# Condition-mixed tokens through a top-two mixture of experts with residual add

A Trainium2 kernel in raw Bass, and a series of changes to it. Each change is traced through the code, then its result is given.

The tensor engine loops over `NTILE` tiles of 128 tokens: `product` mixes each tile by its condition, while gate logits, top-two choices, slot ranks and token lists are computed group by group, four tiles to a group. The vector engine turns tokens, chooses experts and prepares the lists, the scalar engine evacuates the mixed rows and forms high halves, and the sync and Pool queues move weights and rows. During that loop expert 0's weights pass through the four `chunk` buffers and are split into `w_hi` and `w_lo`, so that `EARLY` tiles of expert 0 can begin before the full schedule is known. Later tiles follow the tables that `schedule` builds, gather their rows, and add their halved, rectified results into `out` by accumulating scatters. Semaphores counted in program order tie the engines together, and `Chain` makes the vector engine wait for each instruction passed to it before it goes on.

## The inputs

The reference program's inputs, by name, type and shape:

~~~text
x: float32 [64, 64, 1024]
itok_B_0_15: int32 [64]
L0_cond_weights: float32 [16, 64, 64]
L0_ffn_W_gate: float32 [1024, 8]
L0_ffn_b_gate: float32 [8]
L0_ffn_W_e: float32 [8, 1024, 1024]
L0_ffn_b_e: float32 [8, 1024]
~~~

## The kernel

This version passes the check below. Parts that the changes do not touch are left out, as marked.

~~~python
from contextlib import ExitStack
import numpy as np
import concourse.bass as bass
from concourse import mybir
from concourse.alu_op_type import AluOpType as ALU
P = 128
F32, F32R, BF16 = mybir.dt.float32, mybir.dt.float32r, mybir.dt.bfloat16
I32, U32, F16 = mybir.dt.int32, mybir.dt.uint32, mybir.dt.float16
ACTF = mybir.ActivationFunctionType
AX = mybir.AxisListType
BANK = 512
class Chain:
    def __init__(self, eng, sem):
        self.eng, self.sem, self.n = eng, sem, 0
    def __call__(self, ins):
        self.n += 1
        ins.then_inc(self.sem, 1)
        self.eng.wait_ge(self.sem, self.n)
def build(nc, x, itok, cond_w, gate_w, gate_b, exp_w, exp_b, out, y_dram, table):
    B, C, D = x.shape
    NCOND = cond_w.shape[0]
    E, _, H = exp_w.shape
    TOK = B * C
    PAIR = P // C
    KD = D // P
    NH = H // BANK
    NTILE = TOK // P
    G = 4
    NG = NTILE // G
    EARLY = 7
    FIRST = 3
    TPE = TOK // P
    NT = 2 * TOK // P + E - 1 + EARLY
    NL = NT + 7
    COLS = E * TPE
    Q = 4
    R = P // Q
    DQ = D // Q
    NB = D // R
    WARM = 40
    LAND = 16 * E
    RUN = G * P
    W = P // 2
    KR = RUN // W
    RAW = 4
    HALF = RAW * H
    SURE = 2 * TOK // P
    OS = 4
# ... lines 49 to 54 left out
    with ExitStack() as ctx:
        def sb(name, shape, dt=F32):
            return ctx.enter_context(nc.sbuf_tensor(name, shape, dt))
        def pb(name, shape, dt=F32):
            return ctx.enter_context(nc.psum_tensor(name, shape, dt))
        def sem(name):
            return ctx.enter_context(nc.semaphore(name))
        with ExitStack() as lent:
            def lend(name, shape, dt=F32):
                return lent.enter_context(nc.sbuf_tensor(name, shape, dt))
# ... lines 65 to 67 left out
        with ExitStack() as lent:
# ... lines 69 to 71 left out
            LT = lend("LT", [P, P])
# ... lines 73 to 120 left out
        before = raw[:, 2, G * P + P:G * P + P + P // 2].bitcast(BF16)
        ones = raw[:, 2, G * P + P + P // 2:G * P + 2 * P].bitcast(BF16)
        spare = bias[:, 0:COLS]
        count_i = bias[:, COLS:COLS + P].bitcast(I32)
        zero = bias[0:1, H:2 * H]
        chunk = [raw[:, 0, :], raw[:, 1, :], bias[:, 0:H], bias[:, H:2 * H]]
        fetched = [raw[:, 0, :], raw[:, 1, :]]
        early_t = bias[:, H:2 * H]
        taken = [G * P + 2 * P]
        def small(n):
            at = taken[0]
            taken[0] += n
            assert taken[0] <= H
            return raw[:, 2, at:at + n]
        rev = small(E)
        rev_i = small(E).bitcast(I32)
        top = small(Q)
# ... lines 138 to 151 left out
        words = idx_all[:, :, :].rearrange("p a c -> p (a c)").bitcast(F32)
        used = [0]
        def word(n, parts=P):
            at = used[0]
            used[0] += n
            return words[0:parts, at:at + n]
        sorted8 = word(Q * E).rearrange("p (g e) -> p g e", g=Q)
        each_e = word(E)
        found8 = word(Q * E).bitcast(U32).rearrange("p (g e) -> p g e", g=Q)
        oh = word(2 * Q * E).rearrange("p (r g e) -> p r g e", r=2, g=Q)
        picked = word(2 * Q * E).rearrange("p (r g e) -> p r g e", r=2, g=Q)
        ge_at = words[0:1, used[0]:used[0] + NL * (E - 1)]
        cond = word(B, parts=1).bitcast(I32)
        ge = ge_at.rearrange("p (t e) -> p t e", t=NL)
        assert used[0] - B + NL * (E - 1) <= COLS * Q
# ... lines 167 to 173 left out
        psG = pb("psG", [P, BANK])
        psR = pb("psR", [P, BANK])
        ranks_at, sums_at = slice(0, Q * E), slice(2 * Q * E, 3 * Q * E)
        psX = pb("psX", [P, BANK])
        psL = pb("psL", [P, BANK])
        total_at, from_at = slice(Q * E, Q * E + E), slice(0, Q)
        s_xin = [sem(f"s_xin{i}") for i in range(2 * G)]
        s_xout = [sem(f"s_xout{i}") for i in range(G)]
        s_yout = [sem(f"s_yout{i}") for i in range(G)]
        s_raw0 = [sem(f"s_raw0{i}") for i in range(RAW)]
        s_raw = [sem(f"s_raw{i}") for i in range(RAW)]
        s_copy = [sem(f"s_copy{i}") for i in range(2)]
        s_sc = [sem(f"s_sc{i}") for i in range(NG)]
        s_first = [sem(f"s_first{i}") for i in range(EARLY)]
        s_yx = [sem(f"s_yx{i}") for i in range(2)]
        s_from = sem("s_from")
        s_run, s_fill2, s_list = sem("s_run"), sem("s_fill2"), sem("s_list")
# ... lines 191 to 194 left out
        s_wg, s_g, s_LT, s_u = sem("s_wg"), sem("s_g"), sem("s_LT"), sem("s_u")
        s_mask, s_rank, s_rr, s_sched = sem("s_mask"), sem("s_rank"), sem("s_rr"), sem("s_sched")
        s_hi, s_split, s_bias = sem("s_hi"), sem("s_split"), sem("s_bias")
        s_to, s_pad, s_same = sem("s_to"), sem("s_pad"), sem("s_same")
        s_zt, s_ahi, s_alo, s_mm = sem("s_zt"), sem("s_ahi"), sem("s_alo"), sem("s_mm")
        s_bo, s_out, s_add = sem("s_bo"), sem("s_out"), sem("s_add")
        s_tab, s_idx, s_ixg, s_ixs, s_sp, s_step = (
            sem("s_tab"), sem("s_idx"), sem("s_ixg"), sem("s_ixs"), sem("s_sp"), sem("s_step"))
        STORES = range(NTILE - G, NTILE)
        left = range(0, NTILE - G, 2)
        SPLITS = {5: 0, 7: 1, 10: 2, 13: 3, 16: 4, 19: 5, 23: 6, 26: 7}
        GATE = {G * g + 5: g for g in range(NG - 1)}
        GATE2 = {G * g + 6: g for g in range(NG - 1)}
        UNSTACK = {G * g + 7: g for g in range(NG - 1)}
        RANKS = {G * g + 9: g for g in range(NG - 2)}
        FILL = {G * g + 11: g for g in range(NG - 2)}
        LIST = {G * g + 12: g for g in range(NG - 3)}
        READS = {G * t + 15: t for t in range(G)}
        FROM = {G * t + 19: t for t in range(G)}
        HIGH = G * G * P
        X = 2 * G
        def x_at(s):
            return rows[:, s, :] if s < G else more_x[:, s - G, :]
        def tile(i, c):
            return i * 4 + c, i * 2 + c // 2, c % 4
        def turns(t):
            n, half, m = t
            return half - (2 if m % 2 else 3)
        def out_of(t):
            n, half, m = t
            return o_first[:, n, :] if isinstance(n, int) and n < FIRST else o_sb[m]
        def guard(eng):
            n = eng.value_load(tiles_n[0:1, 0:1], min_val=SURE, max_val=NT)
            def there(t, do):
                with eng.If(n > t):
                    do()
            return there
        def always(t, do):
            do()
        with nc.Block() as block:
            @block.sync
            def _(sp):
                def load(n):
                    sp.dma_start(x_at(n % X), x_rows[n * P:(n + 1) * P, :]).then_inc(s_xin[n % X], 16)
                def store(n):
                    sp.wait_ge(s_xin[n % X], n // X * 16 + 16)
                    sp.dma_start(out[n * P:(n + 1) * P, :], x_at(n % X)).then_inc(s_xout[n % G], 16)
                def read_first(t):
                    sp.wait_ge(s_sc[t], LAND)
                    for q in range(Q):
                        sp.dma_start(first[q * R:(q + 1) * R, t, :], slots_by[:, t, :]).then_inc(s_first[t], 16)
                at = [sp.alloc_register(f"start{e}") for e in range(E)]
                def table_out(g):
# ... lines 248 to 257 left out
                def load_bias(e):
                    sp.dma_start(bias[:, bass.ds((e % 2) * H, H)],
                                 exp_b[bass.ds(e, 1), :].rearrange("o h -> (o h)").partition_broadcast(P)
                                 ).then_inc(s_bias, 16)
                def load_chunk(e, k):
                    sp.dma_start(raw[:, k % RAW, :], w_rows[bass.ds(e * D + k * P, P), :]).then_inc(s_raw[k % RAW], 16)
                def copy(c):
                    if c >= 2:
                        sp.wait_ge(s_copy[c % 2], c // 2 * 16)
                    at = slice(left[c] * P, (left[c] + 2) * P)
                    sp.dma_start(out[at, :].rearrange("(o r) d -> r o d", o=2),
                                 x_rows[at, :].rearrange("(o r) d -> r o d", o=2)).then_inc(s_copy[c % 2], 16)
                sp.dma_start(cond, itok).then_inc(s_cond, 16)
                for n in range(X):
# ... lines 272 to 274 left out
                for n in range(NTILE):
                    if n in STORES:
                        store(n)
                    elif n + X < NTILE:
                        sp.wait_ge(s_y, n + 1)
                        load(n + X)
                    if n in LIST:
                        table_out(LIST[n])
                    if n in READS:
                        read_first(READS[n])
                sp.wait_ge(s_y, NTILE - 2)
                copy(0)
                copy(1)
# ... lines 288 to 300 left out
                for c in range(6, len(left)):
                    copy(c)
                sp.wait_ge(s_alo, EARLY)
                sp.wait_ge(s_bias, 16)
                load_bias(1)
                sp.wait_ge(s_zt, EARLY)
                sp.wait_ge(s_sched, 1)
                sp.wait_ge(s_bd, NTILE * PAIR)
                for k in range(KD):
                    if k >= RAW:
                        sp.wait_ge(s_split, KD + k - RAW + 1)
                    load_chunk(1, k)
                with sp.Fori(2, E, 1) as e:
                    for k in range(KD):
                        sp.wait_ge(s_split, e * KD + (k - RAW + 1))
                        sp.sem_inc(s_sp, 1)
                        load_chunk(e, k)
# ... lines 318 to 324 left out
            def _(pool):
# ... lines 326 to 342 left out
                pool.dma_start(y_dram[0:1, :], zero).then_inc(s_spare, 16)
                pool.dma_start(zeros_at, spare.bitcast(U32)).then_inc(s_fill, 16)
                for q in range(Q):
                    pool.dma_start(wgc[:, q * KD:(q + 1) * KD, :],
                                   gate_w.rearrange("(k q i) e -> q i k e", k=KD, q=Q)[q]).then_inc(s_gw, 16)
                def load_first(k):
                    if k < RAW:
                        pool.wait_ge(s_y, 2 * k + 1)
                    if k == 2:
                        pool.wait_ge(s_fill, 16)
                        pool.wait_ge(s_const, 3)
                    if k == 3:
                        pool.wait_ge(s_spare, 16)
                    if k >= RAW:
                        pool.wait_ge(s_split, k - RAW + 1)
                    pool.dma_start(chunk[k % RAW], w_rows[k * P:(k + 1) * P, :]).then_inc(s_raw0[k % RAW], 16)
                def early(t):
                    if t < 2:
                        pool.wait_ge(s_split, RAW + t + 1)
                    else:
                        pool.wait_ge(s_zt, t - 1)
                    for s in range(G):
                        pool.wait_ge(s_yout[s], 16 * (t + 1))
                    pool.wait_ge(s_from, t + 1)
                    for a in range(Q):
                        pool.indirect_dma_start(
                            out=fetched[t % 2][:, a * DQ:(a + 1) * DQ], out_offset=None,
                            in_=y_parts[0:(1 + (t + 1) * G * P) * Q, :],
                            in_offset=bass.IndirectOffsetOnAxis(ap=from_q[:, t, a:a + 1], axis=0)
                            ).then_inc(s_yx[t % 2], 16)
                def gather(t):
                    n, half, m = t
                    slot = m % 2
                    c = pool.value_load(tile_c[0:1, bass.ds(n, 1)], min_val=0, max_val=COLS - 1)
                    nc.gpsimd.tensor_copy(idx_g[:, slot, :].unsqueeze(2), idx_all[:, :, bass.ds(c, 1)]).then_inc(s_ixg, 1)
                    pool.wait_ge(s_ixg, n - (EARLY - 1))
                    pool.sem_inc(s_step, 1)
                    for a in range(Q):
                        pool.indirect_dma_start(
                            out=rows[:, slot, a * DQ:(a + 1) * DQ], out_offset=None, in_=y_parts[0:(1 + TOK) * Q, :],
                            in_offset=bass.IndirectOffsetOnAxis(ap=idx_g[:, slot, a:a + 1], axis=0)
                            ).then_inc(s_yg[slot], 16)
                def regather(t):
                    pool.wait_ge(s_zt, t[0] - 1)
                    gather(t)
                def scatter_early(t):
                    for j in range(2):
                        pool.wait_ge(s_copy[j], (t + 1) * 16)
                    if t:
                        pool.wait_ge(s_add, t * 16)
                    pool.wait_ge(s_out, t + 1)
                    pool.wait_ge(s_to, t + 1)
                    pool.indirect_dma_start(
                        out=out, out_offset=bass.IndirectOffsetOnAxis(ap=first_to[:, t:t + 1], axis=0),
                        in_=out_of(tile(0, t)), in_offset=None, compute_op=ALU.add).then_inc(s_add, 16)
                def scatter(t):
                    n, half, m = t
                    pool.wait_ge(s_add, n * 16)
                    c = pool.value_load(tile_c[0:1, bass.ds(n, 1)], min_val=0, max_val=COLS - 1)
                    nc.gpsimd.tensor_copy(idx_s[:, m:m + 1], idx_row[:, bass.ds(c, 1)]).then_inc(s_ixs, 1)
                    pool.wait_ge(s_ixs, n - (EARLY - 1))
                    pool.wait_ge(s_out, n + 1)
                    pool.sem_inc(s_step, 1)
                    pool.indirect_dma_start(
                        out=out, out_offset=bass.IndirectOffsetOnAxis(ap=idx_s[:, m:m + 1], axis=0),
                        in_=o_sb[m], in_offset=None, compute_op=ALU.add).then_inc(s_add, 16)
                for k in range(RAW):
                    load_first(k)
                load_first(4)
                load_first(5)
                load_first(6)
                load_first(7)
                early(0)
                early(1)
                early(2)
                early(3)
                early(4)
                pool.wait_ge(s_pad, 16)
                scatter_early(0)
                early(5)
                scatter_early(1)
                early(6)
                scatter_early(2)
                pool.wait_ge(s_y, NTILE - G)
                pool.wait_ge(s_idx, 1)
                gather(tile(0, EARLY))
# ... lines 429 to 448 left out
            def _(pe):
                def product(n, j):
# ... lines 451 to 454 left out
                    for h in range(D // BANK):
                        last = nc.tensor.matmul(psO[j % 2][:, h * BANK:(h + 1) * BANK], bd[:, j % G, :],
                                                x_at(j)[:, h * BANK:(h + 1) * BANK], start=True, stop=True)
                    last.then_inc(s_y, 1)
                def gate(g, odd, half):
                    if half == 0:
                        if not (isinstance(g, int) and g == 0):
                            pe.wait_ge(s_LT, g)
                        pe.wait_ge(s_turn, g * G + G)
                    for b in range(half * (NB // 2), (half + 1) * (NB // 2)):
                        j = b % Q
                        last = nc.tensor.matmul(psG[j * R:(j + 1) * R, 0:P], wgb[:, b, :], turned[:, odd, b, :],
                                                start=(b < Q), stop=(b >= NB - Q), skip_group_check=True,
                                                tile_position=(0, j * R))
                    if half:
                        last.then_inc(s_g, 1)
                def fill(g):
                    pe.wait_ge(s_run, g + 1)
                    if g:
                        pe.wait_ge(s_list, g)
                    for c in range(2 * Q):
                        last = nc.tensor.matmul(psL[0:E * KR, 0:W], run_hot[:, c, :, :].rearrange("p e k -> p (e k)"),
                                                place_hot[:, c, :], start=(c == 0), stop=(c == 2 * Q - 1))
                    last.then_inc(s_fill2, 1)
                def unstack(g):
# ... lines 480 to 482 left out
                    nc.tensor.matmul(psR[:, sums_at], LT[:, :], stack[:, :], start=True, stop=False)
                    nc.tensor.matmul(psR[:, sums_at], ones_f[0:1, :], gb, start=False, stop=True).then_inc(s_u, 1)
                def ranks(g):
                    pe.wait_ge(s_mask, g + 1)
                    for a in range(Q - 1):
                        nc.tensor.matmul(psR[:, (a + 1) * E:Q * E].rearrange("p (a e) -> p a e", e=E), ones,
                                         mask[:, a:a + 1, :].to_broadcast([P, Q - 1 - a, E]), start=(a == 0),
                                         stop=False, skip_group_check=True)
                    nc.tensor.matmul(psR[:, ranks_at], before, mask[:, :, :].rearrange("p a e -> p (a e)"),
                                     start=False, stop=True, skip_group_check=True)
                    for a in range(Q):
                        last = nc.tensor.matmul(psR[:, total_at], ones, mask[:, a, :], start=(a == 0), stop=(a == Q - 1))
                    last.then_inc(s_rank, 1)
                def products(t, ps, e, slot, ks=range(KD), hooks={}):
                    n, half, m = t
                    p = m % 2
# ... lines 499 to 513 left out
                def early_products(t, ks=range(KD), hooks={}):
                    if ks[0] == 0:
                        pe.wait_ge(s_alo, t + 1)
                        pe.wait_ge(s_split, RAW)
                        if t >= 2:
                            pe.wait_ge(s_bo, t - 1)
                        else:
                            pe.wait_ge(s_yc, NTILE - 1 + t)
                    products(tile(0, t), psO[t % 2], 0, 0, ks, hooks)
                def all_products(t):
# ... lines 524 to 526 left out
                    pe.wait_ge(s_alo, n + 1)
                    pe.wait_ge(s_split, e * KD + RAW)
                    pe.wait_ge(s_bo, n - 1)
                    products(t, psO[m % 2], e, slot)
# ... lines 531 to 533 left out
                for n in range(NTILE):
                    product(n, n % X)
                    if n == G - 1:
                        pe.wait_ge(s_gw, 16 * Q)
                        pe.wait_ge(s_same, 1)
                        nc.tensor.matmul(psX[:, 0:NB * E], spread[0:R, :], wgc[:, :, :].rearrange("p b e -> p (b e)"),
                                         start=True, stop=True).then_inc(s_gr, 1)
                    if n == G + 1:
                        pe.wait_ge(s_wg, 1)
# ... lines 543 to 545 left out
                    if n in UNSTACK:
                        unstack(UNSTACK[n])
                    if n in RANKS:
                        ranks(RANKS[n])
                    if n in GATE:
                        gate(GATE[n], GATE[n] % 2, 0)
                    if n in FILL:
                        fill(FILL[n])
                early_products(0, hooks={3: lambda: ranks(NG - 2), 4: lambda: gate(NG - 1, 1, 0),
                                         5: lambda: gate(NG - 1, 1, 1), 7: lambda: unstack(NG - 1)})
                early_products(1, hooks={0: lambda: fill(NG - 2), 2: lambda: ranks(NG - 1), 7: lambda: fill(NG - 1)})
                early_products(2)
                early_products(3)
# ... lines 559 to 571 left out
            def _(act):
# ... lines 573 to 577 left out
                def conditions(g):
                    act.load(regs, cond[0:1, g * (G * PAIR):(g + 1) * (G * PAIR)])
# ... lines 580 to 585 left out
                def y_out(n):
                    s = n % G
                    act.wait_ge(s_y, n + 1)
                    if n >= G:
                        act.wait_ge(s_yout[s], n // G * 16)
# ... lines 591 to 600 left out
                def split_first(k):
                    act.wait_ge(s_raw0[k % RAW], (k // RAW + 1) * 16)
                    nc.scalar.copy(w_hi[:, k * H:(k + 1) * H], chunk[k % RAW]).then_inc(s_hi, 1)
                def split_hi(h):
                    for k in range(RAW):
                        at = ((h + 2) % 4) * HALF + k * H
                        act.wait_ge(s_raw[k], h * 16 + 16)
                        nc.scalar.copy(w_hi[:, bass.ds(at, H)], raw[:, k, :]).then_inc(s_hi, 1)
                def relu(t):
                    n, half, m = t
                    act.wait_ge(s_bo, n + 1)
                    nc.scalar.activation(out_of(t), out_of(t), ACTF.Relu, scale=0.5).then_inc(s_out, 1)
                def early_hi(t):
                    act.wait_ge(s_zt, t + 1)
                    if t >= 2:
                        act.wait_ge(s_mm, t - 1)
                    nc.scalar.copy(a_hi[:, t % 2, :], early_t).then_inc(s_ahi, 1)
                def parts(t):
                    n, half, m = t
                    act.wait_ge(s_zt, n + 1)
                    act.wait_ge(s_mm, n - 1)
                    nc.scalar.copy(a_hi[:, m % 2, :], ys[:, m % 2, :]).then_inc(s_ahi, 1)
# ... lines 623 to 629 left out
                for n in range(NTILE):
# ... lines 631 to 639 left out
                    if n == NTILE - 4:
                        early_hi(0)
                early_hi(1)
                logits_out(NG - 1)
                relu(tile(0, 0))
                early_hi(2)
                relu(tile(0, 1))
                early_hi(3)
                early_hi(4)
                relu(tile(0, 2))
                for g in range(NG):
                    act.wait_ge(s_sc[g], LAND)
                act.wait_ge(s_yout[0], 16 * NG)
                act.wait_ge(s_turn, NTILE)
                for q in range(Q):
                    act.dma_start(ys[q * R:(q + 1) * R, 0, :].rearrange("p (b w) -> p b w", w=P).bitcast(U32),
                                  slots_all).then_inc(s_tab, 16)
                relu(tile(0, 3))
                early_hi(5)
                relu(tile(0, 4))
                early_hi(6)
                relu(tile(0, 5))
                reg = act.alloc_register("split_a")
                act.reg_mov(reg, 0)
# ... lines 664 to 667 left out
                def needed(n):
                    e = act.value_load(tile_e[0:1, bass.ds(n, 1)], min_val=0, max_val=E - 1)
                    split_to(act.snap(e * 2))
                def ahead(n):
                    to = act.value_load(tile_s[0:1, bass.ds(n, 1)], min_val=0, max_val=2 * E)
                    with act.If(act.snap(reg) < to):
                        split_hi(act.snap(reg))
                        act.reg_add(reg, reg, 1)
# ... lines 676 to 694 left out
            def _(dve):
                own = Chain(dve, s_dve)
                V = nc.vector
# ... lines 698 to 701 left out
                dve.wait_ge(s_const, 1)
                V.tensor_copy(it_f, it_i)
                own(V.tensor_scalar(empty_to[:, :], short_i[:, :], float(TOK + 1), None, ALU.add))
                own(V.tensor_scalar(short_i[:, :], short_i[:, :], 5, None, ALU.logical_shift_right))
                own(V.tensor_copy(part_q[:, :], short_i[:, :]))
                own(V.tensor_copy(rev[:, :], rev_i[:, :]))
                own(V.tensor_scalar(each_e[:, :], rev[:, :], -1.0, float(E), ALU.mult, ALU.add))
                own(V.tensor_scalar(less, rev[0:1, :].unsqueeze(1).to_broadcast([1, Q, E]), float(TPE * P),
                                    -float(E * TPE * P), ALU.mult, ALU.add))
                own(V.tensor_tensor(stack[:, :], ident[:, 0:R], ident[:, R:2 * R], ALU.add))
                for j in range(2, Q):
                    own(V.tensor_tensor(stack[:, :], stack[:, :], ident[:, j * R:(j + 1) * R], ALU.add))
                own(V.tensor_copy(spread[:, :].rearrange("p (a i) -> p a i", a=Q), stack[:, :].unsqueeze(1).to_broadcast([P, Q, R])))
                dve.sem_inc(s_same, 1)
                own(V.tensor_reduce(quarter[:, :], ident[:, :].rearrange("p (a i) -> p a i", a=Q), AX.X, ALU.add))
                dve.wait_ge(s_const, 2)
                own(V.tensor_copy(counts[:, :], count_i))
                own(V.tensor_copy(counts_h[:, :], counts[:, :]))
                own(V.tensor_scalar(reach_at[:, :], counts[:, 0:KR + 1], float(W), None, ALU.mult))
                own(V.tensor_copy(toks[:, :], toks_i[:, :]))
                own(V.tensor_scalar(skip[:, :], part_q[:, :], float(P - R), None, ALU.mult))
                own(V.tensor_scalar(toks[:, :], toks[:, :], skip[:, :], None, ALU.add))
                own(V.tensor_scalar(starts[:, 0, :], less[:, 0, :], -1.0, None, ALU.mult))
                dve.sem_inc(s_const, 1)
                def turn_tokens(n):
                    s, g = n % G, n // G
                    dve.wait_ge(s_yc, n + 1)
                    if g >= 2:
                        dve.wait_ge(s_g, g - 1)
                    V.transpose(turned[:, g % 2, :, s * R:(s + 1) * R],
                                ys[:, s, :].rearrange("p (b i) -> p b i", i=R)).then_inc(s_turn, 1)
                def gate_blocks():
                    dve.wait_ge(s_gr, 1)
                    for a in range(Q):
                        at = slice(a * R, (a + 1) * R)
                        own(V.tensor_copy(wgb[at, :, a * E:(a + 1) * E],
                                          psX[at, 0:NB * E].rearrange("p (b e) -> p b e", e=E)))
                    dve.sem_inc(s_wg, 1)
# ... lines 740 to 743 left out
                def split_lo(h):
                    for k in range(RAW):
                        at = ((h + 2) % 4) * HALF + k * H
                        dve.wait_ge(s_hi, (h + 2) * RAW + (k + 1))
                        V.tensor_tensor(w_lo[:, bass.ds(at, H)], raw[:, k, :], w_hi[:, bass.ds(at, H)],
                                        ALU.subtract).then_inc(s_split, 1)
                def choose(g):
                    dve.wait_ge(s_u, g + 1)
                    each = psR[:, sums_at].rearrange("p (a e) -> p a e", e=E)
                    for a in range(Q - 1):
                        V.max(sorted8[:, a, :], each[:, a, :])
                    own(V.max(sorted8[:, Q - 1, :], each[:, Q - 1, :]))
                    for a in range(Q - 1):
                        V.max_index(found8[:, a, :], sorted8[:, a, :], each[:, a, :])
                    own(V.max_index(found8[:, Q - 1, :], sorted8[:, Q - 1, :], each[:, Q - 1, :]))
                    own(V.tensor_tensor(oh, found8[:, :, 0:2].rearrange("p a r -> p r a").unsqueeze(3)
                                        .to_broadcast([P, 2, Q, E]),
                                        each_e[:, :].unsqueeze(1).unsqueeze(1).to_broadcast([P, 2, Q, E]), ALU.is_equal))
                    own(V.tensor_tensor(mask[:, :, :], oh[:, 0, :, :], oh[:, 1, :, :], ALU.add))
                    dve.sem_inc(s_mask, 1)
                def slots(g):
                    dve.wait_ge(s_rank, g + 1)
                    own(V.tensor_tensor(picked, oh, psR[:, ranks_at].rearrange("p (a e) -> p a e", e=E).unsqueeze(1)
                                        .to_broadcast([P, 2, Q, E]), ALU.mult))
                    own(V.tensor_reduce(place[:, :, :], picked, AX.X, ALU.add))
                    own(V.tensor_tensor(so_far, so_far, psR[0:1, total_at], ALU.add))
                    dve.sem_inc(s_rr, 1)
                    if g:
                        dve.wait_ge(s_fill2, g)
                    each = place.rearrange("p r a -> p (r a)")
                    shape = [P, 2 * Q, KR + 1]
                    own(V.tensor_tensor(reach[:, :, :], each.unsqueeze(2).to_broadcast(shape),
                                        reach_at[:, :].unsqueeze(1).to_broadcast(shape), ALU.is_ge))
                    own(V.tensor_reduce(high, reach[:, :, 1:KR], AX.X, ALU.add))
                    own(V.scalar_tensor_tensor(low, high, -float(W), each, ALU.mult, ALU.add))
                    shape = [P, 2 * Q, W]
                    own(V.tensor_tensor(place_hot[:, :, :], counts_h[:, 0:W].unsqueeze(1).to_broadcast(shape),
                                        low.unsqueeze(2).to_broadcast(shape), ALU.is_equal))
                    own(V.tensor_tensor(high_hot, reach[:, :, 0:KR], reach[:, :, 1:KR + 1], ALU.subtract))
                    shape = [P, 2, Q, KR]
                    hot = high_hot.rearrange("p (r a) k -> p r a k", r=2)
                    own(V.tensor_tensor(hot, hot, toks[:, g % G * Q:(g % G + 1) * Q].unsqueeze(1).unsqueeze(3)
                                        .to_broadcast(shape), ALU.mult))
                    shape = [P, 2 * Q, E, KR]
                    own(V.tensor_tensor(run_hot[:, :, :, :],
                                        oh.rearrange("p r a e -> p (r a) e").unsqueeze(3).to_broadcast(shape),
                                        high_hot.unsqueeze(2).to_broadcast(shape), ALU.mult))
                    dve.sem_inc(s_run, 1)
                    if g < EARLY:
                        own(V.scalar_tensor_tensor(less[:, 0, 0:1], so_far[:, 0:1], float((g + 1) * P), less[:, 0, 0:1],
                                                   ALU.subtract, ALU.min))
                    if g < NG - 1:
                        own(V.tensor_tensor(starts[:, g + 1, :], so_far, less[:, 0, :], ALU.subtract))
# ... lines 797 to 806 left out
                def schedule():
                    own(V.tensor_scalar(cnt_f[:, :], so_far, P - 1, None, ALU.add))
                    own(V.tensor_tensor(cnt_f[:, 0:1], cnt_f[:, 0:1], less[:, 0, 0:1], ALU.subtract))
                    own(V.tensor_copy(cnt_i[:, :], cnt_f[:, :]))
                    own(V.tensor_scalar(ntile_i[:, :], cnt_i[:, :], 7, None, ALU.logical_shift_right))
                    V.tensor_copy(ntile[:, :], ntile_i[:, :])
                    own(V.memset(prefix[:, :, :], 0.0))
                    own(V.tensor_copy(prefix[:, 0, E:2 * E], ntile[:, :]))
                    dist, side = 1, 0
                    while dist < E:
                        own(V.tensor_tensor(prefix[:, 1 - side, E:2 * E], prefix[:, side, E:2 * E],
                                            prefix[:, side, E - dist:2 * E - dist], ALU.add))
                        dist, side = dist * 2, 1 - side
                    base = prefix[:, side, E - 1:2 * E]
                    V.tensor_copy(tiles_n[:, :], base[:, E:E + 1])
                    own(V.tensor_scalar(jump[:, :], ntile[:, :], -1.0, TPE, ALU.mult, ALU.add))
                    SH = [1, NL, E - 1]
                    own(V.tensor_tensor(ge, it_f.unsqueeze(2).to_broadcast(SH),
                                        base[:, 1:E].unsqueeze(1).to_broadcast(SH), ALU.is_ge))
                    own(V.tensor_reduce(sums[:, 0, :], ge, AX.X, ALU.add))
                    own(V.tensor_tensor(ge, ge, jump[:, 0:E - 1].unsqueeze(1).to_broadcast(SH), ALU.mult))
                    own(V.tensor_reduce(sums[:, 1, :], ge, AX.X, ALU.add))
                    V.tensor_copy(tile_e[:, :], sums[:, 0, :])
                    V.tensor_tensor(tile_c[:, :], sums[:, 1, :], it_f, ALU.add)
                    own(V.tensor_scalar(halves, sums[:, 0, :], 1.0, E - 1, ALU.add, ALU.min))
                    own(V.tensor_scalar(tile_s[:, :], halves, 2.0, None, ALU.mult))
                    dve.sem_inc(s_sched, 1)
                def read_from(t):
                    dve.wait_ge(s_first[t], Q * 16)
                    own(V.tensor_scalar(from_q[:, t, :], first[:, t, :], float(Q), part_q[:, :], ALU.mult, ALU.add))
                    dve.sem_inc(s_from, 1)
                def early_out(lo, hi):
                    some = parted[:, 0:hi - lo, :]
                    own(V.tensor_copy(some, first[:, lo:hi, :]))
                    own(V.tensor_tensor(some, some, quarter[:, :].unsqueeze(1).to_broadcast([P, hi - lo, Q]), ALU.mult))
                    own(V.tensor_reduce(first_f[:, lo:hi], some, AX.X, ALU.add))
                    to_out(first_to[:, lo:hi], first_f[:, lo:hi], behind[:, lo:hi])
                    dve.sem_inc(s_to, hi - lo)
                def to_out(to, src, empty):
                    own(V.tensor_scalar(empty, src, 1.0, empty_to[:, :], ALU.is_lt, ALU.mult))
                    own(V.scalar_tensor_tensor(to, src, -1.0, empty, ALU.add, ALU.add))
                def finish(t, e):
                    n, half, m = t
                    dve.wait_ge(s_bias, e * 16 + 16)
                    dve.wait_ge(s_mm, n + 1)
                    V.tensor_tensor(out_of(t), psO[m % 2][:, :], bias[:, bass.ds((e % 2) * H, H)], ALU.add).then_inc(s_bo, 1)
                def finish_early(t):
                    if t < FIRST:
                        dve.wait_ge(s_xout[t + 1], 16)
                    elif t % OS >= 2:
                        dve.wait_ge(s_yout[t % OS], 16 * NG)
                    finish(tile(0, t), 0)
                def turn_early(t):
                    dve.wait_ge(s_yx[t % 2], (t // 2 + 1) * (Q * 16))
                    if t:
                        dve.wait_ge(s_alo, t)
                    else:
                        dve.wait_ge(s_split, KD)
                    V.transpose(early_t.rearrange("p (k a i) -> p k a i", k=KD, a=Q),
                                fetched[t % 2].rearrange("p (a k j) -> p k a j", k=KD, a=Q)).then_inc(s_zt, 1)
                def early_lo(t):
                    dve.wait_ge(s_ahi, t + 1)
                    V.tensor_tensor(a_lo[:, t % 2, :], early_t, a_hi[:, t % 2, :], ALU.subtract).then_inc(s_alo, 1)
                def turn_rows(t):
                    n, half, m = t
                    p = m % 2
                    dve.wait_ge(s_yg[p], turns(t) * (Q * 16))
                    V.transpose(ys[:, p, :].rearrange("p (k a i) -> p k a i", k=KD, a=Q),
                                rows[:, p, :].rearrange("p (a k j) -> p k a j", k=KD, a=Q)).then_inc(s_zt, 1)
                def returned(t):
                    dve.wait_ge(s_alo, t[0] - 1)
                    turn_rows(t)
                def parts(t):
                    n, half, m = t
                    p = m % 2
                    dve.wait_ge(s_ahi, n + 1)
                    V.tensor_tensor(a_lo[:, p, :], ys[:, p, :], a_hi[:, p, :], ALU.subtract).then_inc(s_alo, 1)
                for n in range(NTILE):
                    if n == G:
                        gate_blocks()
                    if n == NTILE - 3:
                        early_lo(0)
                    if n in FROM:
                        read_from(FROM[n])
                    if n in UNSTACK:
                        choose(UNSTACK[n])
                    turn_tokens(n)
                    if n in RANKS:
                        slots(RANKS[n])
                    if n in LIST:
                        list_out(LIST[n])
                    if n in SPLITS:
                        split_first(SPLITS[n])
                    if n == NTILE - 4:
                        turn_early(0)
                list_out(NG - 3)
                slots(NG - 2)
# ... lines 904 to 915 left out
                read_from(5)
                turn_early(3)
                early_lo(3)
                turn_early(4)
                finish_early(2)
                early_lo(4)
                read_from(6)
                schedule()
                early_out(4, EARLY)
                finish_early(3)
                turn_early(5)
                early_lo(5)
                dve.wait_ge(s_tab, Q * 16)
                dve.wait_ge(s_yout[1], 16 * NG)
                table_at = [ys[:, i, :].bitcast(U32) for i in range(2)]
                own(V.tensor_copy(table_at[1].rearrange("p (b a j) -> p b a j", a=Q, j=R),
                                  table_at[0].rearrange("p (b j a) -> p b a j", a=Q, j=R)))
                own(V.transpose(table_at[0].rearrange("p (a b i) -> p b a i", a=Q, i=R),
# ... lines 934 to 938 left out
                for q in range(Q):
                    at = slice(q * R, (q + 1) * R)
                    own(V.tensor_copy(ys[at, 1, 0:COLS].rearrange("p (i b) -> p i b", i=R),
                                      ys[at, 0, q * COLS:(q + 1) * COLS].bitcast(U32).rearrange("p (b i) -> p i b", i=R)))
                to_out(idx_row[:, :], ys[:, 1, 0:COLS], ys[:, 1, COLS:2 * COLS])
                dve.sem_inc(s_idx, 1)
                finish_early(4)
                turn_early(6)
                early_lo(6)
                finish_early(5)
                reg = dve.alloc_register("split_v")
                dve.reg_mov(reg, 0)
                def split_to(target):
# ... lines 952 to 958 left out
                def ahead(n):
                    to = dve.value_load(tile_s[0:1, bass.ds(n, 1)], min_val=0, max_val=2 * E)
                    with dve.If(dve.snap(reg) < to):
                        split_lo(dve.snap(reg))
                        dve.reg_add(reg, reg, 1)
                def finish_last(t):
                    e = needed(t[0])
                    dve.wait_ge(s_add, (t[0] - (OS - 1)) * 16)
                    finish(t, e)
                def step(i, c, run):
                    v = i * 4 + c
                    run(v - 1, lambda: (run(v, lambda: (parts(tile(i, c)),
                                                        run(v + 1, lambda: returned(tile(i, c + 1))))),
                                        finish_last(tile(i, c - 1)),
                                        run(v, lambda: ahead(v))))
                turn_rows(tile(0, EARLY))
                parts(tile(0, EARLY))
                dve.wait_ge(s_xout[0], 16)
                dve.wait_ge(s_add, FIRST * 16)
                ahead(EARLY)
                turn_rows(tile(0, EARLY + 1))
                finish_early(EARLY - 1)
                parts(tile(0, EARLY + 1))
                returned(tile(0, EARLY + 2))
                finish_last(tile(0, EARLY))
                ahead(EARLY + 1)
# ... lines 985 to 992 left out
_INS = ["x", "itok_B_0_15", "L0_cond_weights", "L0_ffn_W_gate", "L0_ffn_b_gate", "L0_ffn_W_e", "L0_ffn_b_e"]
def kernel(**inputs):
# ... lines 995 to 1000 left out
    for name in _INS:
# ... lines 1002 to 1005 left out
        aps.append(nc.dram_tensor(f"in_{name}", a.shape, _mybir.dt.from_np(a.dtype), kind="ExternalInput").ap())
# ... lines 1007 to 1009 left out
    out = nc.dram_tensor("out", (tokens + P, features), F32, kind="ExternalOutput").ap()
    y_dram = nc.dram_tensor("y_rows", (tokens + P, features), F32).ap()
    table = nc.dram_tensor("slot_table", (experts * tokens, 1), U32).ap()
# ... lines 1013 to 1016 left out
~~~

## The check

Each version is built for the chip and then run in the instruction-level simulator with its race detector on. The run must end, and the outputs must be finite and agree with the reference within bounds. A version can fail by a data race (a PSUM bank conflict among them), a semaphore race, a deadlock, NaN or inf, wrong values, a read of memory that it has not written, or a refusal by the build. The simulator fills memory that was never written with NaN and refuses most reads of bytes that still belong to an earlier tile.

## Change 1, to the kernel above

~~~diff
--- before.py
+++ after.py
@@ -200,6 +200,7 @@
         s_bo, s_out, s_add = sem("s_bo"), sem("s_out"), sem("s_add")
         s_tab, s_idx, s_ixg, s_ixs, s_sp, s_step = (
             sem("s_tab"), sem("s_idx"), sem("s_ixg"), sem("s_ixs"), sem("s_sp"), sem("s_step"))
+        CHUNK_AT = [1, 3, 6, 9, 12, 15, 18, 21]
         STORES = range(NTILE - G, NTILE)
         left = range(0, NTILE - G, 2)
         SPLITS = {5: 0, 7: 1, 10: 2, 13: 3, 16: 4, 19: 5, 23: 6, 26: 7}
@@ -346,8 +347,7 @@
                     pool.dma_start(wgc[:, q * KD:(q + 1) * KD, :],
                                    gate_w.rearrange("(k q i) e -> q i k e", k=KD, q=Q)[q]).then_inc(s_gw, 16)
                 def load_first(k):
-                    if k < RAW:
-                        pool.wait_ge(s_y, 2 * k + 1)
+                    pool.wait_ge(s_y, CHUNK_AT[k])
                     if k == 2:
                         pool.wait_ge(s_fill, 16)
                         pool.wait_ge(s_const, 3)
@@ -411,8 +411,8 @@
                 load_first(4)
                 load_first(5)
                 load_first(6)
+                early(0)
                 load_first(7)
-                early(0)
                 early(1)
                 early(2)
                 early(3)
@@ -886,11 +886,11 @@
                         gate_blocks()
                     if n == NTILE - 3:
                         early_lo(0)
-                    if n in FROM:
-                        read_from(FROM[n])
                     if n in UNSTACK:
                         choose(UNSTACK[n])
                     turn_tokens(n)
+                    if n in FROM:
+                        read_from(FROM[n])
                     if n in RANKS:
                         slots(RANKS[n])
                     if n in LIST:
~~~

The change makes every `load_first(k)` wait for `s_y` at a count from `CHUNK_AT`, issues `early(0)` ahead of `load_first(7)`, and runs `read_from` after `turn_tokens` in the vector loop. Two things are to be checked: whether the waits of `early(0)` on `s_from` and `s_split` can be met before `load_first(7)` is issued, and whether each `chunk` buffer is free when `load_first` writes it.

`early(0)` awaits `s_split` at `RAW + t + 1` = 5, each `s_yout[s]` at 16 and `s_from` at 1. The fifth split is chunk 4, which `SPLITS` puts at n == 16 of the vector loop, and `load_first(4)` is issued earlier on the same queue. `s_from` rises in `read_from(0)`, at n == 19 by `FROM`, while chunk 7 is not split until n == 26. Standing after `turn_tokens(19)` adds waits on `s_yc` and `s_g`, which products and gates feed. Nothing `early(0)` needs is behind `load_first(7)`.

`CHUNK_AT` gives 1, 3, 6, 9 where `2 * k + 1` gave 1, 3, 5, 7, so no load starts on a lower count. Its counts are reached by products 0, 2, 5, 8, 11, 14, 17 and 20, each ahead of the iteration in `SPLITS` that uses the chunk. `pool.wait_ge(s_split, k - RAW + 1)` stays, so a buffer is refilled only after its former chunk is split. The gather fills `fetched[0]`, the bytes of `chunk[0]`, last used by chunk 4; `load_first(7)` fills `chunk[3]`, in `bias`. The two writes are disjoint.

Verdict: it passes the check.

Result: the version passed the check.

## Change 2, to the kernel above

~~~diff
--- before.py
+++ after.py
@@ -178,7 +178,7 @@
         psL = pb("psL", [P, BANK])
         total_at, from_at = slice(Q * E, Q * E + E), slice(0, Q)
         s_xin = [sem(f"s_xin{i}") for i in range(2 * G)]
-        s_xout = [sem(f"s_xout{i}") for i in range(G)]
+        s_xout = [sem(f"s_xout{i}") for i in range(2 * G)]
         s_yout = [sem(f"s_yout{i}") for i in range(G)]
         s_raw0 = [sem(f"s_raw0{i}") for i in range(RAW)]
         s_raw = [sem(f"s_raw{i}") for i in range(RAW)]
@@ -200,8 +200,9 @@
         s_bo, s_out, s_add = sem("s_bo"), sem("s_out"), sem("s_add")
         s_tab, s_idx, s_ixg, s_ixs, s_sp, s_step = (
             sem("s_tab"), sem("s_idx"), sem("s_ixg"), sem("s_ixs"), sem("s_sp"), sem("s_step"))
-        STORES = range(NTILE - G, NTILE)
-        left = range(0, NTILE - G, 2)
+        X = 2 * G
+        STORES = range(NTILE - X, NTILE)
+        left = range(0, NTILE - X, 2)
         SPLITS = {5: 0, 7: 1, 10: 2, 13: 3, 16: 4, 19: 5, 23: 6, 26: 7}
         GATE = {G * g + 5: g for g in range(NG - 1)}
         GATE2 = {G * g + 6: g for g in range(NG - 1)}
@@ -212,7 +213,6 @@
         READS = {G * t + 15: t for t in range(G)}
         FROM = {G * t + 19: t for t in range(G)}
         HIGH = G * G * P
-        X = 2 * G
         def x_at(s):
             return rows[:, s, :] if s < G else more_x[:, s - G, :]
         def tile(i, c):
@@ -238,7 +238,8 @@
                     sp.dma_start(x_at(n % X), x_rows[n * P:(n + 1) * P, :]).then_inc(s_xin[n % X], 16)
                 def store(n):
                     sp.wait_ge(s_xin[n % X], n // X * 16 + 16)
-                    sp.dma_start(out[n * P:(n + 1) * P, :], x_at(n % X)).then_inc(s_xout[n % G], 16)
+                    sp.wait_ge(s_y, n + 1)
+                    sp.dma_start(out[n * P:(n + 1) * P, :], x_at(n % X)).then_inc(s_xout[n % X], 16)
                 def read_first(t):
                     sp.wait_ge(s_sc[t], LAND)
                     for q in range(Q):
@@ -373,6 +374,8 @@
                 def gather(t):
                     n, half, m = t
                     slot = m % 2
+                    if isinstance(n, int) and n < EARLY + 2:
+                        pool.wait_ge(s_xout[slot], 16)
                     c = pool.value_load(tile_c[0:1, bass.ds(n, 1)], min_val=0, max_val=COLS - 1)
                     nc.gpsimd.tensor_copy(idx_g[:, slot, :].unsqueeze(2), idx_all[:, :, bass.ds(c, 1)]).then_inc(s_ixg, 1)
                     pool.wait_ge(s_ixg, n - (EARLY - 1))
@@ -386,8 +389,12 @@
                     pool.wait_ge(s_zt, t[0] - 1)
                     gather(t)
                 def scatter_early(t):
-                    for j in range(2):
-                        pool.wait_ge(s_copy[j], (t + 1) * 16)
+                    if t < len(left) // 2:
+                        for j in range(2):
+                            pool.wait_ge(s_copy[j], (t + 1) * 16)
+                    else:
+                        for s in range(G):
+                            pool.wait_ge(s_xout[s], 16)
                     if t:
                         pool.wait_ge(s_add, t * 16)
                     pool.wait_ge(s_out, t + 1)
@@ -654,6 +661,8 @@
                 for q in range(Q):
                     act.dma_start(ys[q * R:(q + 1) * R, 0, :].rearrange("p (b w) -> p b w", w=P).bitcast(U32),
                                   slots_all).then_inc(s_tab, 16)
+                early_hi(4)
+                relu(tile(0, 2))
                 relu(tile(0, 3))
                 early_hi(5)
                 relu(tile(0, 4))
@@ -705,7 +714,6 @@
                 own(V.tensor_scalar(short_i[:, :], short_i[:, :], 5, None, ALU.logical_shift_right))
                 own(V.tensor_copy(part_q[:, :], short_i[:, :]))
                 own(V.tensor_copy(rev[:, :], rev_i[:, :]))
-                own(V.tensor_scalar(each_e[:, :], rev[:, :], -1.0, float(E), ALU.mult, ALU.add))
                 own(V.tensor_scalar(less, rev[0:1, :].unsqueeze(1).to_broadcast([1, Q, E]), float(TPE * P),
                                     -float(E * TPE * P), ALU.mult, ALU.add))
                 own(V.tensor_tensor(stack[:, :], ident[:, 0:R], ident[:, R:2 * R], ALU.add))
@@ -852,9 +860,11 @@
                     V.tensor_tensor(out_of(t), psO[m % 2][:, :], bias[:, bass.ds((e % 2) * H, H)], ALU.add).then_inc(s_bo, 1)
                 def finish_early(t):
                     if t < FIRST:
-                        dve.wait_ge(s_xout[t + 1], 16)
+                        dve.wait_ge(s_xout[G + t + 1], 16)
                     elif t % OS >= 2:
                         dve.wait_ge(s_yout[t % OS], 16 * NG)
+                    else:
+                        dve.wait_ge(s_xout[t % OS + 2], 16)
                     finish(tile(0, t), 0)
                 def turn_early(t):
                     dve.wait_ge(s_yx[t % 2], (t // 2 + 1) * (Q * 16))
@@ -886,11 +896,11 @@
                         gate_blocks()
                     if n == NTILE - 3:
                         early_lo(0)
-                    if n in FROM:
-                        read_from(FROM[n])
                     if n in UNSTACK:
                         choose(UNSTACK[n])
                     turn_tokens(n)
+                    if n in FROM:
+                        read_from(FROM[n])
                     if n in RANKS:
                         slots(RANKS[n])
                     if n in LIST:
@@ -973,7 +983,7 @@
                                         run(v, lambda: ahead(v))))
                 turn_rows(tile(0, EARLY))
                 parts(tile(0, EARLY))
-                dve.wait_ge(s_xout[0], 16)
+                dve.wait_ge(s_xout[G], 16)
                 dve.wait_ge(s_add, FIRST * 16)
                 ahead(EARLY)
                 turn_rows(tile(0, EARLY + 1))
~~~

The change stores the last `X` tiles from SBUF instead of the last `G`, re-indexes `s_xout`, adds `early_hi(4)` and `relu(tile(0, 2))` calls, drops the `each_e` instruction and moves `read_from`. Two things are to be checked: whether `each_e` holds the values `choose` compares with `found8`, and whether `early_hi` and `relu` run once per tile, keeping `s_ahi` and `s_out` in step.

`each_e` is `word(E)`, the E words after `sorted8` in `words`, which is a view of `idx_all`. The instruction that filled it, `own(V.tensor_scalar(each_e[:, :], rev[:, :], -1.0, float(E), ALU.mult, ALU.add))`, is dropped from the preamble. `choose` is unchanged and still compares `found8` with `each_e[:, :]` to form `oh`. `UNSTACK` sends the vector loop into `choose(0)` at n == 7, and that comparison reads words of `idx_all` to which nothing was written. On a chip it would match indices against stale bytes and mark arbitrary experts.

The scalar stream now holds `early_hi(4)` and `relu(tile(0, 2))` twice: before the `s_sc` waits and after the table transfers. The second `early_hi` makes `s_ahi` 6, so `early_lo(5)` may start before `early_hi(5)` has written its half. The second `relu` halves `o_first[:, 2, :]` again and brings `s_out` to 4 before tile 3 is rectified. This is a second fault, but both repeats stand behind the first `relu(tile(0, 2))`, whose `s_bo` count of 3 comes from `finish_early(2)` below the vector loop, so the read in `choose(0)` is met first.

Verdict: it reads memory that it has not written, or goes out of bounds.

Result: the version read memory that it had not written, or went out of bounds.

~~~text
RuntimeError: Attempt to read data for sbuf tensor idx_all (id: 32) accessed memory that's uninitialized
~~~

## Change 3, on top of change 1

~~~diff
--- before.py
+++ after.py
@@ -38,6 +38,7 @@
     DQ = D // Q
     NB = D // R
     WARM = 40
+    KEEP = 16
     LAND = 16 * E
     RUN = G * P
     W = P // 2
@@ -126,6 +127,7 @@
         chunk = [raw[:, 0, :], raw[:, 1, :], bias[:, 0:H], bias[:, H:2 * H]]
         fetched = [raw[:, 0, :], raw[:, 1, :]]
         early_t = bias[:, H:2 * H]
+        wide = raw[:, 2, G * P + P:G * P + 2 * P].bitcast(BF16)
         taken = [G * P + 2 * P]
         def small(n):
             at = taken[0]
@@ -549,6 +551,9 @@
                         ranks(RANKS[n])
                     if n in GATE:
                         gate(GATE[n], GATE[n] % 2, 0)
+                    if n == NTILE - 1:
+                        for _ in range(KEEP):
+                            nc.tensor.matmul(psX[:, 0:2 * P], ones, wide, start=True, stop=True)
                     if n in FILL:
                         fill(FILL[n])
                 early_products(0, hooks={3: lambda: ranks(NG - 2), 4: lambda: gate(NG - 1, 1, 0),
@@ -886,11 +891,11 @@
                         gate_blocks()
                     if n == NTILE - 3:
                         early_lo(0)
+                    if n in FROM:
+                        read_from(FROM[n])
                     if n in UNSTACK:
                         choose(UNSTACK[n])
                     turn_tokens(n)
-                    if n in FROM:
-                        read_from(FROM[n])
                     if n in RANKS:
                         slots(RANKS[n])
                     if n in LIST:
~~~

The change adds `KEEP` matmuls of `ones` and a new view `wide` into `psX` at the last tile, and puts `read_from` back ahead of `choose` and `turn_tokens`. Two things are to be checked: whether `psX[:, 0:2 * P]` holds nothing still needed or being accessed by another engine then, and whether the bytes of `raw[:, 2, :]` under `wide` are written and intact when read.

`psX` receives `NB * E` columns at n == G - 1. `gate_blocks` copies them into `wgb`, each copy waited for through `own`, and only then raises `s_wg`; the tensor engine awaits that at n == G + 1. By n == NTILE - 1 those reads, the only ones of `psX` in the printed lines, are over. Each added matmul has `start=True, stop=True` and writes 256 fp32 columns, 1 KiB of the one bank `psX` occupies, so accumulation groups in other banks keep their bits.

`before` and `ones` are the two adjacent halves of `raw[:, 2, G * P + P:G * P + 2 * P]`, and `wide` is exactly both. `ranks` has read both on this queue since n == 9, and `small` allocates from `G * P + 2 * P` upward. `load_chunk(1, 2)` overwrites them only after `s_sched`. `schedule` follows `slots(NG - 2)`, which awaits `ranks(NG - 2)`, a hook of `early_products(0)` issued after the added matmuls. Matmuls complete in program order, as the Trainium skill states under "TensorE: Matmul & The Clock Gate". `read_from(t)`, at n == 4t + 19, needs `read_first(t)`, issued at 4t + 15, and nothing from the `choose` it now precedes.

Verdict: it passes the check.

Result: the version passed the check.

## Change 4, on top of change 1

~~~diff
--- before.py
+++ after.py
@@ -38,6 +38,7 @@
     DQ = D // Q
     NB = D // R
     WARM = 40
+    KEEP = 16
     LAND = 16 * E
     RUN = G * P
     W = P // 2
@@ -126,6 +127,7 @@
         chunk = [raw[:, 0, :], raw[:, 1, :], bias[:, 0:H], bias[:, H:2 * H]]
         fetched = [raw[:, 0, :], raw[:, 1, :]]
         early_t = bias[:, H:2 * H]
+        wide = raw[:, 2, G * P + P:G * P + 2 * P].bitcast(BF16)
         taken = [G * P + 2 * P]
         def small(n):
             at = taken[0]
@@ -411,8 +413,8 @@
                 load_first(4)
                 load_first(5)
                 load_first(6)
+                load_first(7)
                 early(0)
-                load_first(7)
                 early(1)
                 early(2)
                 early(3)
~~~

The change defines `KEEP` and the view `wide`, which no printed line uses, and issues `load_first(7)` before `early(0)` again. Two things are to be checked: whether `load_first(7)` can meet its waits on `s_y` and `s_split` without `early(0)` having been issued, and whether `early(0)` still fills `fetched[0]` after the last read of that buffer as `chunk[0]` and before `turn_early(0)`.

`load_first(7)` waits for `s_y` at `CHUNK_AT[7]` = 21 and for `s_split` at `k - RAW + 1` = 4. The first is given by `product(20)`, the second by the split of chunk 3, at n == 13 of the vector loop. What `early(0)` produces is 64 counts on `s_yx[0]`, and these are awaited in `turn_early(0)`, at n == NTILE - 4. Both waits of the load are thus met with the gather still queued behind it, and chunk 7 is on its way for its split at n == 26.

`early(0)` writes `fetched[0]`, the bytes `raw[:, 0, :]` of `chunk[0]`. Chunks 0 and 4 pass through that buffer; 5, 6 and 7 go to `chunk[1]`, `chunk[2]` and `chunk[3]`. Its wait for `s_split` at `RAW + t + 1` = 5 covers the split of chunk 4, the last read. `s_from` reaches 1 at n == 19. `turn_early(0)` reads only at `s_yx[0]` = 64, all of the four gathers, and writes `early_t`, the bytes of `chunk[3]`, only at `s_split` = `KD`, after chunk 7 is split. `early(2)` cannot add to `s_yx[0]` sooner, as it awaits `s_zt` at 1.

Verdict: it passes the check.

Result: the version passed the check.
